# A change to a kernel

A Trainium2 kernel in raw Bass. Each change is traced through the code before it is run; then its result is given, and at the end why.

## The inputs

From the reference program:

~~~python
kernel_name = 'mk_seq_postln_d1_jaxref_r8_e687d2'
_drawn_inputs = setup_inputs
def setup_inputs(seed: int=0):
    np.random.seed(seed)
    _w = jnp.asarray
    def _L0_attn_setup():
        import jax, jax.numpy as jnp
        import numpy as np
        DIM = 128
        HEADS = 16
        HEAD_DIM = DIM // HEADS
        FEAT = 32
        B, N = (4, 512)
        def _elu1(x):
            return jnp.where(x > 0, x + 1.0, jnp.exp(x))
        key = jax.random.key(seed)
        k_x, k_qkv, k_proj, k_wo, k_bo = jax.random.split(key, 5)
        x = jax.random.normal(k_x, (B, N, DIM), dtype=jnp.float32)
        w_qkv = jax.random.normal(k_qkv, (DIM, 3 * DIM), dtype=jnp.float32) * (1.0 / np.sqrt(DIM))
        proj_matrix = jax.random.normal(k_proj, (HEADS, HEAD_DIM, FEAT), dtype=jnp.float32) * (1.0 / np.sqrt(HEAD_DIM))
        w_out = jax.random.normal(k_wo, (DIM, DIM), dtype=jnp.float32) * (1.0 / np.sqrt(DIM))
        b_out = jax.random.normal(k_bo, (DIM,), dtype=jnp.float32) * 0.01
        return {'x': x, 'w_qkv': w_qkv, 'proj_matrix': proj_matrix, 'w_out': w_out, 'b_out': b_out}
    _L0_attn_in = _L0_attn_setup()
    def _L0_ffn_setup():
        import jax, jax.numpy as jnp
        import numpy as np
        B, S, H, F, E = (4, 256, 128, 512, 8)
        key = jax.random.key(seed)
        ks = jax.random.split(key, 8)
        s = 1.0 / np.sqrt(H)
        sf = 1.0 / np.sqrt(F)
        return {'x': jax.random.normal(ks[0], (B, S, H), jnp.float32), 'wr': jax.random.uniform(ks[1], (H, E), jnp.float32, -s, s), 'br': jax.random.uniform(ks[2], (E,), jnp.float32, -s, s), 'w1': jax.random.uniform(ks[3], (E, H, F), jnp.float32, -s, s), 'b1': jax.random.uniform(ks[4], (E, F), jnp.float32, -s, s), 'w2': jax.random.uniform(ks[5], (E, F, H), jnp.float32, -sf, sf), 'b2': jax.random.uniform(ks[6], (E, H), jnp.float32, -sf, sf)}
    _L0_ffn_in = _L0_ffn_setup()
    _d = {'L0_attn_x': _L0_attn_in['x'], 'L0_attn_w_qkv': _L0_attn_in['w_qkv'], 'L0_attn_proj_matrix': _L0_attn_in['proj_matrix'], 'L0_attn_w_out': _L0_attn_in['w_out'], 'L0_attn_b_out': _L0_attn_in['b_out'], 'L0_ffn_wr': _L0_ffn_in['wr'], 'L0_ffn_br': _L0_ffn_in['br'], 'L0_ffn_w1': _L0_ffn_in['w1'], 'L0_ffn_b1': _L0_ffn_in['b1'], 'L0_ffn_w2': _L0_ffn_in['w2'], 'L0_ffn_b2': _L0_ffn_in['b2']}
    _x0 = _d['L0_attn_x']
    _d['L0_attn_x'] = jax.random.normal(jax.random.fold_in(jax.random.key(seed), 1), (4, 1024, 128), dtype=_x0.dtype)
    del _x0
    return _d
def setup_inputs(seed=0):
    import zlib
    import numpy as np
    out = dict(_drawn_inputs(seed))
    spreads = {}
    factors = {'L0_ffn_b1': 3.144}
    for name, (base, spread) in spreads.items():
        noise = np.random.default_rng([zlib.crc32(name.encode()), seed]).standard_normal(out[name].shape)
        drawn = base * np.exp(spread * noise) if base else spread * noise
        out[name] = jnp.asarray(drawn.astype(out[name].dtype))
    for name, factor in factors.items():
        out[name] = (out[name] * factor).astype(out[name].dtype)
    return out
~~~

## The kernel

This version passes the check below. Parts that the changes do not touch are left out, as marked.

~~~python
from contextlib import ExitStack
import concourse.bass as bass
from concourse import mybir
F32 = mybir.dt.float32
F32R = mybir.dt.float32r
BF16 = mybir.dt.bfloat16
I32 = mybir.dt.int32
U32 = mybir.dt.uint32
ALU = mybir.AluOpType
ACT = mybir.ActivationFunctionType
AX = mybir.AxisListType
ENG = mybir.EngineType
P = 128
LN_EPS = 1e-5
DEN_EPS = 1e-8
def build(nc, x, w_qkv, proj, w_out, b_out, wr, br, w1, b1, w2, b2, out):
    B, N, D = x.shape
    H, HD, F = proj.shape
    E, _, FF = w1.shape
    T = B * N // P
    TB = N // P
    GT = 4
    G = T // GT
    NF = H * F
    C = NF // P
    HC = H // C
    CD = HC * HD
    FC = FF // P
    NT = T + E - 1
    CAP = B * N + P
    RW = D + 4
    NO_TOKEN = 1 << 20
# ... lines 33 to 36 left out
    sorted_rows = nc.dram_tensor("sorted_rows", [E * CAP, RW], F32, kind="Internal").ap()
    ctx = ExitStack()
    with ctx:
        def sb(name, shape, dt=F32):
            return ctx.enter_context(nc.sbuf_tensor(name, shape, dt))
        def sem(name):
            return ctx.enter_context(nc.semaphore(name))
        pair = [ctx.enter_context(nc.psum_tensor(f"pair{i}", [P, 1024], F32)) for i in range(3)]
        bank = [pair[i // 2][:, (i % 2) * 512:(i % 2 + 1) * 512] for i in range(6)]
        bank += [ctx.enter_context(nc.psum_tensor(f"bank{i}", [P, 512], F32)) for i in range(6, 8)]
        ident = sb("ident", [P, P])
        before = sb("before", [P, P], BF16)
# ... lines 49 to 61 left out
        block_mask = sb("block_mask", [P, 2 * D])
        ones_kv = sb("ones_kv", [P, CD])
        den_eps = sb("den_eps", [P, 1])
# ... lines 65 to 71 left out
        WB = 6
        w1_slot = sb("w1_slot", [P, WB, FF])
        WX = FF + D + FC
# ... lines 75 to 83 left out
        KB = 4
        kfeat = sb("kfeat", [P, KB, NF])
        VB = 2 * GT
        vals = sb("vals", [P, VB, D + E])
        x_score = sb("x_score", [P, T, E])
        kvT = sb("kvT", [P, 2 * D])
        kv_diag = sb("kv_diag", [P, B * 2 * D])
        QB = 3
        XR = 4
        qexp = sb("qexp", [P, QB, 512])
        qfeat = sb("qfeat", [P, 2, C, 512])
        den_inv = sb("den_inv", [P, 2, 512])
        newton = sb("newton", [P, 512])
        attnT = sb("attnT", [P, 2, GT * P])
        res = sb("res", [P, 2, GT, D])
        stats = sb("stats", [P, GT, 6])
        mean_var = sb("mean_var", [P, 2, GT, 2])
        var_eps = sb("var_eps", [P, 2, GT])
        rstd = sb("rstd", [P, 2, GT])
        shift = sb("shift", [P, 2, GT])
        x1 = sb("x1", [P, XR, GT, RW])
        mid_score = sb("mid_score", [P, 2, GT, E])
# ... lines 106 to 120 left out
        kept = sb("kept", [1, E - 1])
        base = sb("base", [1, 1])
        tiles_end = sb("tiles_end", [1, E + 1])
        jump = sb("jump", [1, E - 1])
# ... lines 125 to 133 left out
        PR = 8
        PC = 3
        NPF = E * CAP // (P * PR * PC)
        assert NPF * P * PR * PC == E * CAP
        pad_rows = sb("pad_rows", [P, PR, RW])
        XS = 12
        NY = 4
        xs = sb("xs", [P, XS, RW])
        RB = 4
        NP = (NT + 1) // 2
# ... lines 144 to 157 left out
        zeroed = sem("zeroed")
# ... lines 159 to 188 left out
        xb_done = sem("xb_done")
        q_pre = sem("q_pre")
        q_exp = sem("q_exp")
        q_done = sem("q_done")
        attn_pre = sem("attn_pre")
        log_ready = sem("log_ready")
        inv_ready = sem("inv_ready")
        newton_ready = sem("newton_ready")
        rden_ready = sem("rden_ready")
        attnT_ready = sem("attnT_ready")
        out_pre = sem("out_pre")
        res_ready = sem("res_ready")
        stats_ready = sem("stats_ready")
        mv_ready = sem("mv_ready")
        ve_ready = sem("ve_ready")
        rstd_ready = sem("rstd_ready")
        shift_ready = sem("shift_ready")
        number_ready = sem("number_ready")
        x1_ready = sem("x1_ready")
# ... lines 208 to 235 left out
        TAB_A, TAB_B = 14, 16
        def reach(eng, s, count):
            if not isinstance(count, int) or count > 0:
                eng.wait_ge(s, count)
        def offset(eng, kind, table, t, most):
            if t == 0:
                eng.wait_ge(tab_step, TAB_A)
            if t == NA:
                eng.wait_ge(tab_step, TAB_A + TAB_B)
            return nc.values_load(table[0:1, t:t + 1], engines=(kind,), min_val=0, max_val=most,
                                  skip_runtime_bounds_check_because="made on the chip from counts that add up")
        def product(out, weights, moving, spans, start=True):
            for w, m in ((0, 0), (0, 1), (1, 0)):
                for to, of in spans:
                    last = nc.tensor.matmul(out[:, to], weights[:, w, :], moving[:, m, of], start=(start and w + m == 0), stop=(w == 1))
            return last
        HALF = NF // 2
        UT, UB = T // 2, TB // 2
# ... lines 254 to 258 left out
        def kvT_pair(b):
            return ((b + 1) * TB + 4) % 3 if b < B - 1 else 2
# ... lines 261 to 263 left out
        num_bank, den_bank = bank[3], bank[6]
# ... lines 265 to 267 left out
        GA = 5
        NA = -((E * (P - 1) - GA * GT * P) // P)
        FIRST_PART = 2
        PARTS = 5
# ... lines 272 to 274 left out
        def _(sp):
            sp.dma_start(wqkv_sb[:, :], w_qkv).then_inc(const_in, 16)
            sp.dma_start(proj_sb[:, :], proj.rearrange("h d f -> (h d) f")).then_inc(const_in, 16)
            def load_x(g):
                sp.dma_start(x_all[:, g * GT:(g + 1) * GT, :], x_groups[g]).then_inc(x_loaded[g], 16)
# ... lines 280 to 290 left out
            def prefill(n):
                sp.dma_start(empty_rows[n], pad_rows[:, :, :].rearrange("p r w -> p (r w)").unsqueeze(1).to_broadcast([P, PC, PR * RW])
                             ).then_inc(prefilled, 16)
# ... lines 294 to 301 left out
            def load_rows(t):
                reach(sp, xs_turned, t - XS + 1)
                if t >= XS:
                    sp.wait_ge(stored[t % NY], 16 * ((t - XS) // NY + 1))
                at = offset(sp, ENG.SP, row_tab, t, E * CAP - P)
                sp.dma_start(xs[:, t % XS, :], sorted_rows[bass.ds(at, P), :]).then_inc(xs_loaded[t % XS], 16)
                reach(sp, hid_pre, t - WB + 1)
                at = offset(sp, ENG.SP, e_tab, t, (E - 1) * FF)
                sp.dma_start(w1_slot[:, t % WB, :], w1_pieces[bass.ds(at, FF), :].rearrange("(p c) d -> p (c d)", c=FC)
                             ).then_inc(w1_loaded[t % WB], 16)
            for i in range(XR):
# ... lines 313 to 320 left out
        def _(pool):
            g_ = nc.gpsimd
            g_.memset(ident[:, :], 1.0).then_inc(zeroed, 1)
            g_.memset(before[:, :], 1.0).then_inc(zeroed, 1)
            g_.memset(head_mask[:, :], 1.0).then_inc(zeroed, 1)
            g_.memset(ones_bf[:, :], 1.0)
            g_.memset(ones_kv[:, :], 1.0)
            g_.memset(mean_of[:, :], 1.0 / D)
            g_.memset(den_eps[:, :], DEN_EPS)
            g_.memset(zero[:, :], 0.0)
            g_.memset(minus_one[:, :], -1.0)
            g_.memset(share[:, :], 1.0 / P)
            g_.memset(block_mask[:, :], 1.0).then_inc(zeroed, 1)
            g_.memset(onehot[:, :, :], 0.0)
            g_.memset(minus_half[:, :], -0.5)
            g_.memset(x1[:, :, :, :], 0.0).then_inc(zeroed, 1)
            g_.memset(pad_rows[:, :, :], 0.0).then_inc(zeroed, 1)
            g_.memset(ones_e[:, :], 1.0)
            g_.memset(tiles_end[:, :], 0.0)
            pool.wait_ge(zeroed, 6)
            g_.affine_select(out=ident[:, :], in_=ident[:, :], compare_op=ALU.is_equal, fill=0.0, base=0,
                             pattern=[[-1, P]], channel_multiplier=1)
            g_.affine_select(out=before[:, :], in_=before[:, :], compare_op=ALU.is_gt, fill=0.0, base=0,
                             pattern=[[1, P]], channel_multiplier=-1)
            g_.affine_select(out=head_mask[:, :], in_=head_mask[:, :], compare_op=ALU.is_ge, fill=0.0, base=0,
                             pattern=[[-HD, H]], channel_multiplier=1).then_inc(zeroed, 1)
            g_.affine_select(out=block_mask[:, :], in_=block_mask[:, :], compare_op=ALU.is_ge, fill=0.0, base=0,
                             pattern=[[0, 2 * C], [-F, HC], [0, HD]], channel_multiplier=1).then_inc(zeroed, 1)
            pool.wait_ge(zeroed, 8)
            g_.affine_select(out=head_mask[:, :], in_=head_mask[:, :], compare_op=ALU.is_ge, fill=0.0, base=HD - 1,
                             pattern=[[HD, H]], channel_multiplier=-1)
            g_.affine_select(out=block_mask[:, :], in_=block_mask[:, :], compare_op=ALU.is_ge, fill=0.0, base=F - 1,
                             pattern=[[0, 2 * C], [F, HC], [0, HD]], channel_multiplier=-1)
            g_.iota(expert_no[:, :], pattern=[[1, E]], base=0, channel_multiplier=0, allow_small_or_imprecise_dtypes=True)
            g_.iota(region[:, :], pattern=[[CAP, E]], base=0, channel_multiplier=0, allow_small_or_imprecise_dtypes=True)
            g_.iota(next_row[:, :], pattern=[[CAP, E]], base=0, channel_multiplier=0, allow_small_or_imprecise_dtypes=True)
            g_.iota(tile_no[:, :], pattern=[[1, NT]], base=0, channel_multiplier=0, allow_small_or_imprecise_dtypes=True)
            g_.iota(region_up[:, :], pattern=[[CAP, E]], base=1 - P, channel_multiplier=0, allow_small_or_imprecise_dtypes=True)
            g_.iota(pad_rows[:, :, D:D + 1].bitcast(I32), pattern=[[0, PR], [0, 1]], base=NO_TOKEN, channel_multiplier=0).then_inc(pool_consts, 1)
            def residual_base(g):
                tiles = slice(g * GT, (g + 1) * GT)
                if g == 0:
                    pool.wait_ge(const_in, 16 * 7)
                pool.wait_ge(x_turned, (g + 1) * GT)
                g_.tensor_tensor(x_all[:, tiles, :], x_all[:, tiles, :],
                                 bout_sb[:, :].unsqueeze(1).to_broadcast([P, GT, D]), ALU.add).then_inc(xb_done, 1)
                at = g * GT % VB
                pool.wait_ge(v_ready, (g + 1) * GT)
                pool.wait_ge(wout_ready, 2)
                g_.tensor_tensor(x_score[:, tiles, :], vals[:, at:at + GT, D:D + E],
                                 bout_score[:, :].unsqueeze(1).to_broadcast([P, GT, E]), ALU.add).then_inc(xw_ready, 1)
            def inverse_deviation(g):
                par = g % 2
                pool.wait_ge(ve_ready, g + 1)
                reach(pool, x1_ready, g - 1)
                g_.tensor_tensor(rstd[:, par, :], var_eps[:, par, :], minus_half[:, :], ALU.pow).then_inc(rstd_ready, 1)
            def token_numbers(g):
                ring = g % XR
                if g >= XR:
                    pool.wait_ge(scattered[ring], 16 * GT * (g // XR))
                g_.iota(x1[:, ring, :, D:D + 1].bitcast(I32), pattern=[[P, GT], [0, 1]], base=g * GT * P,
                        channel_multiplier=1).then_inc(number_ready, 1)
            def scatter(g, tiles):
                ring = g % XR
                pool.wait_ge(dest_ready, g + 1)
                pool.wait_ge(x1_ready, g + 1)
                pool.wait_ge(number_ready, g + 1)
                if g == 0:
                    pool.wait_ge(prefilled, 16 * NPF)
                for i in tiles:
                    g_.indirect_dma_start(out=sorted_rows, out_offset=bass.IndirectOffsetOnAxis(ap=dest[:, ring, i:i + 1], axis=0),
                                          in_=x1[:, ring, i, :], in_offset=None).then_inc(scattered[ring], 16)
            def group_step(s):
                if 0 <= s - 2 < G:
                    token_numbers(s - 2)
                    inverse_deviation(s - 2)
                if 0 <= s - 3 < G:
                    scatter(s - 3, range(GT))
            last_token = pool.to_reg(B * N - 1)
            def inverse_deviations(j):
                n = min(2, NT - 2 * j)
                pool.wait_ge(ve3_ready, j + 1)
                reach(pool, y_ready, 2 * (j - 1))
                g_.tensor_tensor(rstd3[:, j % 2, 0:n], ve3[:, j % 2, 0:n], minus_half[:, 0:n], ALU.pow).then_inc(rstd3_ready, 1)
            def store(t):
                pool.wait_ge(y_ready, t + 1)
                g_.indirect_dma_start(out=out_rows, out_offset=bass.IndirectOffsetOnAxis(ap=xs[:, t % XS, D:D + 1].bitcast(I32), axis=0),
                                      in_=y[:, t % NY, :], in_offset=None, bounds_check=last_token,
                                      oob_is_err=False).then_inc(stored[t % NY], 16)
            def tile_step(s):
                if s == NT - 1:
                    inverse_deviations(s // 2)
                if 0 <= s - 2 < NT:
                    store(s - 2)
                if s % 2 == 1 and 0 <= s < NT - 1:
                    inverse_deviations(s // 2)
# ... lines 417 to 433 left out
            for i in range(NY):
                pool.wait_ge(stored[i], 16 * len(range(i, NT, NY)))
        @block.tensor
        def _(pe):
# ... lines 438 to 440 left out
            for i in range(2):
                nc.tensor.transpose(bank[0][:, i * P:(i + 1) * P], wqkv_sb[:, i * D:(i + 1) * D], ident[:, :]).then_inc(w_turned, 1)
            mm(bank[3][:, 0:E], mean_of[:, :], wr_sb[:, :], start=True, stop=True).then_inc(wr_mean, 1)
            nc.tensor.transpose(bank[4][:, 0:P], wout_sb[:, 0:D], ident[:, :]).then_inc(wout_turned, 1)
            pe.wait_ge(b1_in, 16)
# ... lines 446 to 448 left out
            for i in (1, 0):
                mm(bank[1 + i][:, :], wT[:, i, :], proj_diag[:, :, :].rearrange("p h f -> p (h f)"),
                   start=True, stop=True).then_inc(w_feat_pre, 1)
            pe.wait_ge(woutT_ready, 1)
            pe.wait_ge(wr_mid_ready, 1)
            mm(bank[5][:, 0:E], woutT[:, :], wr_mid[:, :], start=True, stop=True)
            mm(bank[5][:, E:2 * E], bout_col[:, :].to_broadcast([P, P]), wr_mid[:, :], start=True, stop=True).then_inc(wout_pre, 1)
            def turn_pair(u):
                pe.wait_ge(x_loaded[2 * u // GT], 16)
                reach(pe, xT_low, u)
                for t in (2 * u, 2 * u + 1):
                    nc.tensor.transpose(xT_bank[:, t % 2 * P:(t % 2 + 1) * P], x_all[:, t, :], ident[:, :]).then_inc(x_turned, 1)
# ... lines 461 to 473 left out
            def add_kv(t):
# ... lines 475 to 479 left out
                for a in range(2):
                    for k in range(C):
                        heads = slice(k * CD, (k + 1) * CD)
                        last = mm(kv_bank[heads, a * P:(a + 1) * P], ones_kv[:, :] if a else vals[:, t % VB, heads],
                                  kfeat[:, t % KB, k * P:(k + 1) * P],
                                  start=(t % TB == 0 and a == 0), stop=(t % TB == TB - 1), skip_group_check=True)
                last.then_inc(kv_added, 1)
            def turn_kv(b):
                pe.wait_ge(kvT_kept, b + 1)
                pe.wait_ge(k_done, min((b + 1) * TB + 2, T))
                for a in range(2):
                    last = nc.tensor.transpose(kvT_part[kvT_pair(b)][:, a * P:(a + 1) * P], kvT[:, a * P:(a + 1) * P], ident[:, :])
                last.then_inc(kvT_turned, 1)
            for u in range(-2, UT + 3):
                if u > UB and u % UB == 2:
# ... lines 495 to 503 left out
            def q_chunk(g, k):
                n = g * C + k
                reach(pe, q_done, n - QB + 1)
                mm(q_bank[n % QB][:, :], ones_bf[:, :], share[:, :].to_broadcast([P, 512]), start=True, stop=False)
                product(q_bank[n % QB], wq_part[:, :, k * P:(k + 1) * P], xT_all[:, :, g * 512:(g + 1) * 512],
                        [(slice(0, 512), slice(0, 512))], start=False).then_inc(q_pre, 1)
            def attend(g):
                b = g * GT // TB
                pe.wait_ge(q_done, C * (g + 1))
                pe.wait_ge(kv_kept, B)
                reach(pe, attnT_ready, g)
                for a in range(2):
                    for k in range(C):
                        heads = slice(k * CD, (k + 1) * CD)
                        at = (b * 2 + a) * D + k * CD
                        last = mm((den_bank, num_bank)[a == 0][heads, :], kv_diag[:, at:at + CD], qfeat[:, g % 2, k, :],
                                  start=True, stop=True, skip_group_check=True)
                last.then_inc(attn_pre, 1)
            def project(g):
                pe.wait_ge(attnT_ready, g + 1)
                reach(pe, res_ready, g)
                reach(pe, mid_ready, g)
                for i in range(GT):
                    last = mm(o_tiles[:, i // 2, i % 2, :], attnT[:, g % 2, i * P:(i + 1) * P], wout_sb[:, :],
                              start=True, stop=True)
                last.then_inc(out_pre, 1)
            def ranks(g):
                pe.wait_ge(onehot_ready, g + 1)
                reach(pe, next_ready, g)
                reach(pe, row_ready, g)
                slots = s_bank[:, 64:64 + (GT + 1) * E]
                mm(slots, before[:, :], onehot[:, :, :].rearrange("p i e -> p (i e)"), start=True, stop=False)
                for i in range(GT):
                    last = mm(s_bank[:, 64 + (i + 1) * E:64 + (GT + 1) * E], ones_bf[:, :],
                              onehot[:, i:i + 1, :].to_broadcast([P, GT - i, E]), start=False, stop=(i == GT - 1))
                last.then_inc(rank_pre, 1)
            def group_step(s):
                if s < G:
                    q_chunk(s, 0)
                    q_chunk(s, 1)
                if 0 <= s - 3 < G:
                    ranks(s - 3)
                if s < G:
                    q_chunk(s, 2)
                if 0 <= s - 2 < G:
                    project(s - 2)
                if s < G:
                    q_chunk(s, 3)
                if 0 <= s - 1 < G:
                    attend(s - 1)
            w_at = {}
            def weights_of(t):
                w_at[t] = offset(pe, ENG.PE, w_tab, t, (E - 1) * WX)
                if t == 0:
                    pe.wait_ge(ffn_in, 16 * (FC + 1))
            def turn(t):
                pe.wait_ge(xs_loaded[t % XS], 16 * (t // XS + 1))
                reach(pe, xsT_ready, t)
                nc.tensor.transpose(xs_bank[:, 0:P], xs[:, t % XS, 0:D], ident[:, :]).then_inc(xs_turned, 1)
            def up(t):
                pe.wait_ge(xsT_ready, t + 1)
                pe.wait_ge(w1_loaded[t % WB], 16 * (t // WB + 1))
                reach(pe, hT_ready, FC * (t - 1))
                for k in range(FC):
                    last = mm(h_bank[t % 2][:, k * P:(k + 1) * P], w1_slot[:, t % WB, k * P:(k + 1) * P], xsT[:, t % 2, :],
                              start=True, stop=True)
                last.then_inc(hid_pre, 1)
            def down(t):
                if t == 0:
                    pe.wait_ge(attnT_ready, G)
                if t == 2:
                    pe.wait_ge(res_ready, G)
                    pe.wait_ge(mid_ready, G)
                reach(pe, yx_ready, t - 3)
                for k in range(FC):
                    pe.wait_ge(hT_ready, FC * t + k + 1)
                    last = mm(y_bank[t % 4][:, 0:D], hT[:, t % 2, k * P:(k + 1) * P],
                              w2_sb[:, bass.ds(w_at[t] + k * D, D)], start=(k == 0), stop=(k == FC - 1))
                last.then_inc(y_pre, 1)
            def tile_step(s):
                if s + 2 < NT:
                    turn(s + 2)
                if 0 <= s + 1 < NT:
                    up(s + 1)
                if s + 2 < NT:
                    weights_of(s + 2)
                if 0 <= s < NT:
                    down(s)
            for s in range(G):
                group_step(s)
            ranks(G - 3)
            attend(G - 1)
            project(G - 2)
            tile_step(-2)
            project(G - 1)
            tile_step(-1)
            ranks(G - 2)
            for s in range(NT):
                tile_step(s)
                if s == 1:
                    ranks(G - 1)
        @block.scalar
        def _(act):
            a_ = nc.scalar
            a_.preload_act_table_set("natural_log_exp_and_others")
            act.wait_ge(w_turned, 2)
            a_.copy(wT[:, :, :].rearrange("p a b -> p (a b)"), bank[0][:, 0:2 * P]).then_inc(w_turn_kept, 1)
            act.wait_ge(wout_turned, 1)
            a_.copy(woutT[:, :], bank[4][:, 0:P]).then_inc(woutT_ready, 1)
            a_.copy(wkv_part[:, 0, NF:NF + D], wqkv_sb[:, 2 * D:3 * D]).then_inc(w_high, 1)
            for i in (1, 0):
                act.wait_ge(w_feat_pre, 2 - i)
                a_.copy((wq_part, wkv_part)[i][:, 0, 0:NF], bank[1 + i][:, :]).then_inc(w_high, 1)
            act.wait_ge(pool_consts, 1)
            def keep_xT(u):
                act.wait_ge(x_turned, 2 * u + 2)
                a_.copy(xT_all[:, 0, 2 * u * P:(2 * u + 2) * P], xT_bank[:, 0:2 * P]).then_inc(xT_high, 1)
            def exp_keys(t):
                act.wait_ge(kv_pre, t + 1)
                reach(act, k_done, t - 2)
                e = kexp[:, t % 3, :].rearrange("p (a f) -> p a f", a=2)
                if t % 2:
                    a_.activation(e, keys[t % 3], ACT.Relu, bias=zero[:, :], scale=-1.0).then_inc(k_neg, 1)
                    act.wait_ge(k_neg, t // 2 + 1)
                    a_.activation(kexp[:, t % 3, :], kexp[:, t % 3, :], ACT.Exp, bias=zero[:, :], scale=-1.0).then_inc(k_exp, 1)
                else:
                    a_.activation(e, keys[t % 3], ACT.Exp).then_inc(k_exp, 1)
            def keep_values(t):
                if t >= VB:
                    act.wait_ge(kv_added, t - VB + 1)
                    act.wait_ge(xw_ready, (t - VB) // GT + 1)
                a_.copy(vals[:, t % VB, :], values[t % 3]).then_inc(v_ready, 1)
            def keep_kvT(b):
                act.wait_ge(kv_added, (b + 1) * TB)
                reach(act, kvT_turned, b)
                a_.copy(kvT[:, :], kv_bank[:, 0:2 * P]).then_inc(kvT_kept, 1)
            for u in range(-2, UT + 2):
                if u > UB and u % UB == 1:
# ... lines 642 to 647 left out
                    keep_xT(u + 2)
            def exp_q(g, k):
                n = g * C + k
                act.wait_ge(q_pre, n + 1)
                reach(act, q_done, n - QB + 1)
                a_.activation(qexp[:, n % QB, :], q_bank[n % QB][:, :], ACT.Exp, bias=minus_one[:, :]).then_inc(q_exp, 1)
            def inverse(g):
                act.wait_ge(attn_pre, g + 1)
                reach(act, rden_ready, g - 1)
                a_.activation(den_inv[:, g % 2, :], den_bank[:, :], ACT.Ln, bias=den_eps[:, :]).then_inc(log_ready, 1)
                act.wait_ge(log_ready, g + 1)
                a_.activation(den_inv[:, g % 2, :], den_inv[:, g % 2, :], ACT.Exp, bias=zero[:, :], scale=-1.0).then_inc(inv_ready, 1)
            def layer_norm(g):
                par = g % 2
                act.wait_ge(shift_ready, g + 1)
                act.wait_ge(number_ready, g + 1)
                for i in range(GT):
                    last = a_.activation(x1[:, g % XR, i, 0:D], res[:, par, i, :], ACT.Identity,
                                         bias=shift[:, par, i:i + 1], scale=rstd[:, par, i:i + 1])
                last.then_inc(x1_ready, 1)
            def group_step(s):
                if s < G:
                    exp_q(s, 0)
                    exp_q(s, 1)
                if s < G:
                    exp_q(s, 2)
                if s < G:
                    exp_q(s, 3)
                if 0 <= s - 1 < G:
                    inverse(s - 1)
                if 0 <= s - 2 < G:
                    layer_norm(s - 2)
            w_at = {}
            def tile_step(s):
                if s + 2 < NT:
                    t = s + 2
                    act.wait_ge(xs_turned, t + 1)
                    reach(act, hid_pre, t - 1)
                    a_.copy(xsT[:, t % 2, :], xs_bank[:, 0:P]).then_inc(xsT_ready, 1)
                    w_at[t] = offset(act, ENG.Activation, w_tab, t, (E - 1) * WX)
                if 0 <= s + 1 < NT:
                    t = s + 1
                    if t == 0:
                        act.wait_ge(b1_ready, 1)
                        act.wait_ge(attn_pre, G)
                    reach(act, y_pre, t - 1)
                    act.wait_ge(hid_pre, t + 1)
                    for k in range(FC):
                        a_.activation(hT[:, t % 2, k * P:(k + 1) * P], h_bank[t % 2][:, k * P:(k + 1) * P], ACT.Gelu,
                                      bias=w2_sb[:, bass.ds(w_at[t] + (FF + D + k), 1)]).then_inc(hT_ready, 1)
            for s in range(G):
                group_step(s)
            inverse(G - 1)
            layer_norm(G - 2)
            tile_step(-2)
            tile_step(-1)
            layer_norm(G - 1)
            for s in range(NT):
                tile_step(s)
        @block.vector
        def _(dve):
            v = nc.vector
            dve.wait_ge(pool_consts, 1)
# ... lines 711 to 732 left out
            def low_part(u):
                cols = slice(2 * u * P, (2 * u + 2) * P)
                dve.wait_ge(xT_high, u + 1)
                v.tensor_tensor(xT_all[:, 1, cols], xT_bank[:, 0:2 * P], xT_all[:, 0, cols].bitcast(F32),
                                ALU.subtract).then_inc(xT_low, 1)
            def features(t):
# ... lines 739 to 744 left out
                if t > TB and t % TB == 4:
                    keep_kv(t // TB - 1)
                reach(dve, kv_added, t - KB + 1)
                dve.wait_ge(v_ready, t + 1)
                if t % 2:
# ... lines 750 to 752 left out
            def keep_kv(b):
                dve.wait_ge(kvT_turned, b + 1)
                v.tensor_tensor(kv_diag[:, b * 2 * D:(b + 1) * 2 * D], kvT_part[kvT_pair(b)], block_mask[:, :],
                                ALU.mult).then_inc(kv_kept, 1)
            for u in range(-2, UT):
# ... lines 758 to 760 left out
                if u + 2 < UT:
                    low_part(u + 2)
            keep_kv(B - 1)
            def q_features(g, k):
                n = g * C + k
                dve.wait_ge(q_exp, n + 1)
                reach(dve, attn_pre, g - 1)
                v.scalar_tensor_tensor(qfeat[:, g % 2, k, :], q_bank[n % QB][:, :], 1.0, qexp[:, n % QB, :],
                                       ALU.max, ALU.min).then_inc(q_done, 1)
            def normalise_attn(g):
                dve.wait_ge(inv_ready, g + 1)
                v.scalar_tensor_tensor(newton[:, :], den_bank[:, :], DEN_EPS, den_inv[:, g % 2, :],
                                       ALU.add, ALU.mult).then_inc(newton_ready, 1)
                dve.wait_ge(newton_ready, g + 1)
                v.scalar_tensor_tensor(newton[:, :], newton[:, :], 2.0, den_inv[:, g % 2, :],
                                       ALU.subtract, ALU.mult).then_inc(rden_ready, 1)
                dve.wait_ge(rden_ready, g + 1)
                reach(dve, out_pre, g - 1)
                v.scalar_tensor_tensor(attnT[:, g % 2, :], num_bank[:, :], -1.0, newton[:, :],
                                       ALU.mult, ALU.mult).then_inc(attnT_ready, 1)
            def residual(g):
                par = g % 2
                dve.wait_ge(out_pre, g + 1)
                dve.wait_ge(xb_done, g + 1)
                reach(dve, x1_ready, g - 1)
                v.tensor_tensor(res[:, par, :, :].rearrange("p (a i) d -> p a i d", a=2), o_tiles[:, :, :, 0:D],
                                x_all[:, g * GT:(g + 1) * GT, :].rearrange("p (a i) d -> p a i d", a=2), ALU.add).then_inc(res_ready, 1)
                dve.wait_ge(xw_ready, g + 1)
                v.tensor_tensor(mid_score[:, par, :, :].rearrange("p (a i) d -> p a i d", a=2), o_tiles[:, :, :, D:D + E],
                                x_score[:, g * GT:(g + 1) * GT, :].rearrange("p (a i) d -> p a i d", a=2),
                                ALU.add).then_inc(mid_ready, 1)
                dve.wait_ge(res_ready, g + 1)
                for i in range(GT):
                    last = v.bn_stats(stats[:, i, :], res[:, par, i, :])
                last.then_inc(stats_ready, 1)
                dve.wait_ge(stats_ready, g + 1)
                for i in range(GT):
                    last = v.bn_aggr(mean_var[:, par, i, :], stats[:, i, :])
                last.then_inc(mv_ready, 1)
                dve.wait_ge(mv_ready, g + 1)
                v.tensor_scalar(var_eps[:, par, :], mean_var[:, par, :, 1], LN_EPS, None, ALU.add).then_inc(ve_ready, 1)
            def shift_of(g):
                par = g % 2
                dve.wait_ge(rstd_ready, g + 1)
                reach(dve, x1_ready, g - 1)
                v.scalar_tensor_tensor(shift[:, par, :], mean_var[:, par, :, 0], -1.0, rstd[:, par, :],
                                       ALU.mult, ALU.mult).then_inc(shift_ready, 1)
            def route(g):
                par = g % 2
                dve.wait_ge(rstd_ready, g + 1)
                dve.wait_ge(mid_ready, g + 1)
                v.tensor_tensor(scaled[:, :, :], mid_score[:, par, :, :], rstd[:, par, :].unsqueeze(2).to_broadcast([P, GT, E]),
                                ALU.mult).then_inc(scaled_ready, 1)
                dve.wait_ge(scaled_ready, g + 1)
                v.tensor_tensor(score[:, :, :], scaled[:, :, :],
                                br_sb[:, :].unsqueeze(1).to_broadcast([P, GT, E]), ALU.add).then_inc(score_ready, 1)
                dve.wait_ge(score_ready, g + 1)
                for i in range(GT):
                    last = v.max(top[:, i, :], score[:, i, :])
                last.then_inc(top_ready, 1)
                dve.wait_ge(top_ready, g + 1)
                for i in range(GT):
                    last = v.max_index(top_at[:, i, :], top[:, i, :], score[:, i, :])
                last.then_inc(top_at_ready, 1)
                dve.wait_ge(top_at_ready, g + 1)
                v.tensor_tensor(onehot[:, 0:GT, :], expert_no[:, :].unsqueeze(1).to_broadcast([P, GT, E]),
                                top_at[:, :, 0:1].to_broadcast([P, GT, E]), ALU.is_equal).then_inc(onehot_ready, 1)
            def rows(g):
                ring = g % XR
                dve.wait_ge(rank_pre, g + 1)
                if g:
                    dve.wait_ge(next_ready, g)
                slots = s_bank[:, 64:64 + (GT + 1) * E].rearrange("p (i e) -> p i e", e=E)
                v.tensor_tensor(row_of[:, :, :], slots[:, 0:GT, :], next_row[:, :].unsqueeze(1).to_broadcast([P, GT, E]),
                                ALU.add).then_inc(row_ready, 1)
                dve.wait_ge(row_ready, g + 1)
                v.tensor_tensor(next_row[:, :], slots[:, GT, :], next_row[:, :], ALU.add).then_inc(next_ready, 1)
                v.tensor_tensor(row_pick[:, :, :], row_of[:, :, :], onehot[:, 0:GT, :], ALU.mult).then_inc(pick_ready, 1)
                dve.wait_ge(pick_ready, g + 1)
                if g >= XR:
                    dve.wait_ge(scattered[ring], 16 * GT * (g // XR))
                with nc.allow_low_precision(reason="row numbers are exact integers"):
                    v.tensor_reduce(dest[:, ring, :], row_pick[:, :, :], AX.X, ALU.add).then_inc(dest_ready, 1)
            def group_step(s):
                if 0 <= s - 2 < G:
                    normalise_attn(s - 2)
                if s < G:
                    q_features(s, 0)
                    q_features(s, 1)
                    q_features(s, 2)
                if 0 <= s - 2 < G:
                    residual(s - 2)
                if 0 <= s - 3 < G:
                    rows(s - 3)
                if s < G:
                    q_features(s, 3)
                if 0 <= s - 2 < G:
                    shift_of(s - 2)
                    route(s - 2)
            done = [0]
            def then(ins):
                done[0] += 1
                ins.then_inc(tab_step, 1)
                dve.wait_ge(tab_step, done[0])
            def tiles_of_experts(start):
                then(v.tensor_tensor(used_i[:, :], next_row[0:1, :], start[0:1, :], ALU.subtract))
                then(v.tensor_scalar(tiles_i[:, :], used_i[:, :], P.bit_length() - 1, None, ALU.arith_shift_right))
                then(v.tensor_copy(tiles_f[:, :], tiles_i[:, :]))
            def ends_passed(tiles, n):
                then(v.tensor_tensor(past[:, tiles, :], tile_no[:, tiles].unsqueeze(2).to_broadcast([1, n, E - 1]),
                                     tiles_end[:, 1:E].unsqueeze(1).to_broadcast([1, n, E - 1]), ALU.is_ge))
            def experts_of_tiles(tiles, n):
                then(v.tensor_reduce(t_expert[:, tiles], past[:, tiles, :], AX.X, ALU.add))
                then(v.tensor_tensor(past_jump[:, tiles, :], past[:, tiles, :],
                                     jump[:, :].unsqueeze(1).to_broadcast([1, n, E - 1]), ALU.mult))
                then(v.tensor_reduce(t_jump[:, tiles], past_jump[:, tiles, :], AX.X, ALU.add))
            def weights_of_tiles(tiles):
                then(v.tensor_scalar(e_tab[:, tiles], t_expert[:, tiles], float(FF), None, ALU.mult))
                then(v.tensor_scalar(w_tab[:, tiles], t_expert[:, tiles], float(WX), None, ALU.mult))
            def first_tables():
                tiles = slice(0, NA)
                dve.wait_ge(next_ready, GA)
                tiles_of_experts(region)
                then(v.tensor_tensor_scan(tiles_end[:, 1:E + 1], ones_e[:, :], tiles_f[:, :], 0.0, ALU.mult, ALU.add))
                then(v.tensor_scalar(tiles_end[:, :], tiles_end[:, :], float(NA), None, ALU.min))
                then(v.tensor_tensor(first_tiles[:, :], tiles_end[:, 1:E + 1], tiles_end[:, 0:E], ALU.subtract))
                then(v.tensor_scalar(jump[:, :], first_tiles[:, 0:E - 1], -float(P), float(CAP), ALU.mult, ALU.add))
                ends_passed(tiles, NA)
                experts_of_tiles(tiles, NA)
                then(v.scalar_tensor_tensor(row_tab[:, tiles], tile_no[:, tiles], float(P), t_jump[:, tiles], ALU.mult, ALU.add))
                weights_of_tiles(tiles)
                assert done[0] == TAB_A
# ... lines 893 to 913 left out
            def residual_of_tile(t):
# ... lines 915 to 923 left out
                if par or t == NT - 1:
                    j, n = t // 2, par + 1
                    dve.wait_ge(mv3_ready, t + 1)
                    reach(dve, rstd3_ready, j - 1)
                    v.tensor_scalar(ve3[:, j % 2, 0:n], mv3[:, ring + 1 - n:ring + 1, 1], LN_EPS, None, ALU.add).then_inc(ve3_ready, 1)
            def normalise_tile(t):
                ring = t % RB
                dve.wait_ge(rstd3_ready, t // 2 + 1)
                if t >= NY:
                    dve.wait_ge(stored[t % NY], 16 * (t // NY))
                v.tensor_scalar(y[:, t % NY, :], res3[:, ring, :], mv3[:, ring, 0:1], rstd3[:, t // 2 % 2, t % 2:t % 2 + 1],
                                ALU.subtract, ALU.mult).then_inc(y_ready, 1)
            def tile_step(s):
                if s + 2 < NT:
                    if s + 2 == 0:
                        dve.wait_ge(ffn_in, 16 * (FC + 1))
                    w_at[s + 2] = offset(dve, ENG.DVE, w_tab, s + 2, (E - 1) * WX)
                if 0 <= s < NT:
                    residual_of_tile(s)
                if 2 <= s < NT and s % 2 == 0:
                    normalise_tile(s - 2)
                    normalise_tile(s - 1)
                if s == NT:
                    normalise_tile(s - 1)
            for s in range(G):
                group_step(s)
            normalise_attn(G - 2)
            first_tables()
            residual(G - 2)
            normalise_attn(G - 1)
            rows(G - 3)
            shift_of(G - 2)
            route(G - 2)
            tile_step(-2)
            tile_step(-1)
            residual(G - 1)
            rows(G - 2)
            shift_of(G - 1)
            route(G - 1)
            for s in range(NT + 1):
                tile_step(s)
                if s == 1:
                    rows(G - 1)
                if FIRST_PART <= s < FIRST_PART + PARTS:
                    last_tables(s - FIRST_PART)
_INS = ['L0_attn_x', 'L0_attn_w_qkv', 'L0_attn_proj_matrix', 'L0_attn_w_out', 'L0_attn_b_out', 'L0_ffn_wr',
        'L0_ffn_br', 'L0_ffn_w1', 'L0_ffn_b1', 'L0_ffn_w2', 'L0_ffn_b2']
_OUTS = [((4, 1024, 128), 'float32')]
def kernel(**inputs):
# ... lines 973 to 978 left out
    for name in _INS:
        a = _np.ascontiguousarray(inputs[name])
        arrays[f"in_{name}_dram"] = a
        args.append(nc.dram_tensor(f"in_{name}_dram", a.shape, _mybir.dt.from_np(a.dtype), kind="ExternalInput").ap())
    for i, (shape, dtype) in enumerate(_OUTS):
        dt = _mybir.dt.from_np(_np.dtype(dtype))
        args.append(nc.dram_tensor(f"out_{i}_dram", shape, dt, kind="ExternalOutput").ap())
# ... lines 986 to 990 left out
~~~

## The check

Each version is built for the chip and then run in the instruction-level simulator with its race detector on. The run must end, and the outputs must be finite and agree with the reference within bounds. A version can fail by a data race, a semaphore race, a deadlock, NaN or inf, wrong values, a read of memory that it has not written, or a refusal by the build. The simulator fills memory that was never written with NaN and refuses most reads of bytes that still belong to an earlier tile.

## Change 1, to the kernel above

~~~diff
--- before.py
+++ after.py
@@ -92,8 +92,9 @@
         XR = 4
         qexp = sb("qexp", [P, QB, 512])
         qfeat = sb("qfeat", [P, 2, C, 512])
-        den_inv = sb("den_inv", [P, 2, 512])
-        newton = sb("newton", [P, 512])
+        den_inv = sb("den_inv", [P, 2, P])
+        newton = sb("newton", [P, P])
+        spread = sb("spread", [P, P])
         attnT = sb("attnT", [P, 2, GT * P])
         res = sb("res", [P, 2, GT, D])
         stats = sb("stats", [P, GT, 6])
@@ -195,6 +196,7 @@
         inv_ready = sem("inv_ready")
         newton_ready = sem("newton_ready")
         rden_ready = sem("rden_ready")
+        den_spread = sem("den_spread")
         attnT_ready = sem("attnT_ready")
         out_pre = sem("out_pre")
         res_ready = sem("res_ready")
@@ -331,26 +333,33 @@
             g_.memset(minus_one[:, :], -1.0)
             g_.memset(share[:, :], 1.0 / P)
             g_.memset(block_mask[:, :], 1.0).then_inc(zeroed, 1)
+            g_.memset(spread[:, :], 1.0).then_inc(zeroed, 1)
             g_.memset(onehot[:, :, :], 0.0)
             g_.memset(minus_half[:, :], -0.5)
             g_.memset(x1[:, :, :, :], 0.0).then_inc(zeroed, 1)
             g_.memset(pad_rows[:, :, :], 0.0).then_inc(zeroed, 1)
             g_.memset(ones_e[:, :], 1.0)
             g_.memset(tiles_end[:, :], 0.0)
-            pool.wait_ge(zeroed, 6)
+            pool.wait_ge(zeroed, 7)
             g_.affine_select(out=ident[:, :], in_=ident[:, :], compare_op=ALU.is_equal, fill=0.0, base=0,
                              pattern=[[-1, P]], channel_multiplier=1)
             g_.affine_select(out=before[:, :], in_=before[:, :], compare_op=ALU.is_gt, fill=0.0, base=0,
                              pattern=[[1, P]], channel_multiplier=-1)
             g_.affine_select(out=head_mask[:, :], in_=head_mask[:, :], compare_op=ALU.is_ge, fill=0.0, base=0,
                              pattern=[[-HD, H]], channel_multiplier=1).then_inc(zeroed, 1)
-            g_.affine_select(out=block_mask[:, :], in_=block_mask[:, :], compare_op=ALU.is_ge, fill=0.0, base=0,
-                             pattern=[[0, 2 * C], [-F, HC], [0, HD]], channel_multiplier=1).then_inc(zeroed, 1)
-            pool.wait_ge(zeroed, 8)
+            g_.affine_select(out=block_mask[:, 0:D], in_=block_mask[:, 0:D], compare_op=ALU.is_ge, fill=0.0, base=0,
+                             pattern=[[0, C], [-F, HC], [0, HD]], channel_multiplier=1).then_inc(zeroed, 1)
+            g_.affine_select(out=block_mask[:, D:2 * D], in_=block_mask[:, D:2 * D], compare_op=ALU.is_ge, fill=0.0, base=0,
+                             pattern=[[P, C], [0, 2], [-F, H]], channel_multiplier=1).then_inc(zeroed, 1)
+            g_.affine_select(out=spread[:, :], in_=spread[:, :], compare_op=ALU.is_equal, fill=0.0, base=0,
+                             pattern=[[0, 1], [-1, H], [0, HD]], channel_multiplier=1).then_inc(zeroed, 1)
+            pool.wait_ge(zeroed, 11)
             g_.affine_select(out=head_mask[:, :], in_=head_mask[:, :], compare_op=ALU.is_ge, fill=0.0, base=HD - 1,
                              pattern=[[HD, H]], channel_multiplier=-1)
-            g_.affine_select(out=block_mask[:, :], in_=block_mask[:, :], compare_op=ALU.is_ge, fill=0.0, base=F - 1,
-                             pattern=[[0, 2 * C], [F, HC], [0, HD]], channel_multiplier=-1)
+            g_.affine_select(out=block_mask[:, 0:D], in_=block_mask[:, 0:D], compare_op=ALU.is_ge, fill=0.0, base=F - 1,
+                             pattern=[[0, C], [F, HC], [0, HD]], channel_multiplier=-1)
+            g_.affine_select(out=block_mask[:, D:2 * D], in_=block_mask[:, D:2 * D], compare_op=ALU.is_ge, fill=0.0, base=F - 1,
+                             pattern=[[-P, C], [0, 2], [F, H]], channel_multiplier=-1)
             g_.iota(expert_no[:, :], pattern=[[1, E]], base=0, channel_multiplier=0, allow_small_or_imprecise_dtypes=True)
             g_.iota(region[:, :], pattern=[[CAP, E]], base=0, channel_multiplier=0, allow_small_or_imprecise_dtypes=True)
             g_.iota(next_row[:, :], pattern=[[CAP, E]], base=0, channel_multiplier=0, allow_small_or_imprecise_dtypes=True)
@@ -512,13 +521,23 @@
                 pe.wait_ge(q_done, C * (g + 1))
                 pe.wait_ge(kv_kept, B)
                 reach(pe, attnT_ready, g)
-                for a in range(2):
-                    for k in range(C):
-                        heads = slice(k * CD, (k + 1) * CD)
-                        at = (b * 2 + a) * D + k * CD
-                        last = mm((den_bank, num_bank)[a == 0][heads, :], kv_diag[:, at:at + CD], qfeat[:, g % 2, k, :],
-                                  start=True, stop=True, skip_group_check=True)
+                for k in range(C):
+                    heads = slice(k * CD, (k + 1) * CD)
+                    at = b * 2 * D + k * CD
+                    mm(num_bank[heads, :], kv_diag[:, at:at + CD], qfeat[:, g % 2, k, :],
+                       start=True, stop=True, skip_group_check=True)
+                for k in range(C):
+                    at = (b * 2 + 1) * D + k * CD
+                    for i in range(GT):
+                        last = mm(den_bank[i * CD:(i + 1) * CD, 0:P], kv_diag[:, at:at + CD], qfeat[:, g % 2, k, i * P:(i + 1) * P],
+                                  start=(k == 0), stop=(k == C - 1), skip_group_check=True)
                 last.then_inc(attn_pre, 1)
+            def spread_inverse(g):
+                pe.wait_ge(rden_ready, g + 1)
+                for i in range(GT):
+                    rows_of_tile = slice(i * CD, (i + 1) * CD)
+                    last = mm(den_bank[:, i * P:(i + 1) * P], spread[rows_of_tile, :], newton[rows_of_tile, :], start=True, stop=True)
+                last.then_inc(den_spread, 1)
             def project(g):
                 pe.wait_ge(attnT_ready, g + 1)
                 reach(pe, res_ready, g)
@@ -541,6 +560,8 @@
                 if s < G:
                     q_chunk(s, 0)
                     q_chunk(s, 1)
+                if 0 <= s - 2 < G:
+                    spread_inverse(s - 2)
                 if 0 <= s - 3 < G:
                     ranks(s - 3)
                 if s < G:
@@ -592,9 +613,11 @@
             for s in range(G):
                 group_step(s)
             ranks(G - 3)
+            spread_inverse(G - 2)
             attend(G - 1)
             project(G - 2)
             tile_step(-2)
+            spread_inverse(G - 1)
             project(G - 1)
             tile_step(-1)
             ranks(G - 2)
@@ -654,7 +677,7 @@
             def inverse(g):
                 act.wait_ge(attn_pre, g + 1)
                 reach(act, rden_ready, g - 1)
-                a_.activation(den_inv[:, g % 2, :], den_bank[:, :], ACT.Ln, bias=den_eps[:, :]).then_inc(log_ready, 1)
+                a_.activation(den_inv[:, g % 2, :], den_bank[:, 0:P], ACT.Ln, bias=den_eps[:, :]).then_inc(log_ready, 1)
                 act.wait_ge(log_ready, g + 1)
                 a_.activation(den_inv[:, g % 2, :], den_inv[:, g % 2, :], ACT.Exp, bias=zero[:, :], scale=-1.0).then_inc(inv_ready, 1)
             def layer_norm(g):
@@ -767,16 +790,18 @@
                 reach(dve, attn_pre, g - 1)
                 v.scalar_tensor_tensor(qfeat[:, g % 2, k, :], q_bank[n % QB][:, :], 1.0, qexp[:, n % QB, :],
                                        ALU.max, ALU.min).then_inc(q_done, 1)
-            def normalise_attn(g):
+            def inverse_of_den(g):
                 dve.wait_ge(inv_ready, g + 1)
-                v.scalar_tensor_tensor(newton[:, :], den_bank[:, :], DEN_EPS, den_inv[:, g % 2, :],
+                reach(dve, den_spread, g)
+                v.scalar_tensor_tensor(newton[:, :], den_bank[:, 0:P], DEN_EPS, den_inv[:, g % 2, :],
                                        ALU.add, ALU.mult).then_inc(newton_ready, 1)
                 dve.wait_ge(newton_ready, g + 1)
                 v.scalar_tensor_tensor(newton[:, :], newton[:, :], 2.0, den_inv[:, g % 2, :],
                                        ALU.subtract, ALU.mult).then_inc(rden_ready, 1)
-                dve.wait_ge(rden_ready, g + 1)
+            def normalise_attn(g):
+                dve.wait_ge(den_spread, g + 1)
                 reach(dve, out_pre, g - 1)
-                v.scalar_tensor_tensor(attnT[:, g % 2, :], num_bank[:, :], -1.0, newton[:, :],
+                v.scalar_tensor_tensor(attnT[:, g % 2, :], num_bank[:, :], -1.0, den_bank[:, :],
                                        ALU.mult, ALU.mult).then_inc(attnT_ready, 1)
             def residual(g):
                 par = g % 2
@@ -843,9 +868,12 @@
                     v.tensor_reduce(dest[:, ring, :], row_pick[:, :, :], AX.X, ALU.add).then_inc(dest_ready, 1)
             def group_step(s):
                 if 0 <= s - 2 < G:
+                    inverse_of_den(s - 2)
+                if s < G:
+                    q_features(s, 0)
+                if 0 <= s - 2 < G:
                     normalise_attn(s - 2)
                 if s < G:
-                    q_features(s, 0)
                     q_features(s, 1)
                     q_features(s, 2)
                 if 0 <= s - 2 < G:
@@ -947,11 +975,13 @@
                     normalise_tile(s - 1)
             for s in range(G):
                 group_step(s)
+            inverse_of_den(G - 2)
             normalise_attn(G - 2)
             first_tables()
             residual(G - 2)
+            inverse_of_den(G - 1)
+            rows(G - 3)
             normalise_attn(G - 1)
-            rows(G - 3)
             shift_of(G - 2)
             route(G - 2)
             tile_step(-2)
~~~

### Trace

1. Hunks in order.
 - `den_inv` becomes [P, 2, P], `newton` becomes [P, P], and `spread` [P, P] is new. SBUF shrinks.
 - `den_spread` is a new semaphore.
 - Pool gains one memset with an increment. `block_mask` is cut in halves with two patterns, `spread` is selected, and the waits become 7 and 11.
 - `attend` keeps the numerator in `num_bank`, and packs the denominator into `den_bank[i*CD:(i+1)*CD, 0:P]`.
 - `spread_inverse` is new and writes all of `den_bank`. It is placed in `group_step` and in the tail.
 - ACT's Ln reads `den_bank[:, 0:P]`.
 - DVE splits `normalise_attn` into `inverse_of_den` and `normalise_attn`, and reorders them with `q_features` and `rows(G - 3)`.

2. Constants: H=16, HD=8, F=32, NF=512, C=4, HC=4, CD=32, GT=4, T=32, TB=8, G=8.

3. Do the `zeroed` counts agree? Memsets with increments are ident, before, head_mask, block_mask, spread, x1 and pad_rows, which is 7. The first selects add head_mask 1, block_mask 2 and spread 1, which is 11. `pool.wait_ge(zeroed, 11)` therefore covers all of them. Both second selects on `block_mask` follow that wait, and `pool_consts` follows them. Any wait on `zeroed` in left-out lines cannot be judged.

4. Is the new right half of `block_mask` correct? Its columns are (k, r, h) with counts 4·2·16=128. The first select keeps 128k + p − 32h ≥ 0, the second 31 − 128k + 32h − p ≥ 0. So feature 128k+p belongs to head h. For k=1, p=40 the feature is 168, and head 5 is kept. Chunk k's 32 columns hold 16 heads twice. `kvT`'s right half was made with `ones_kv`, so every column of a chunk carries the same feature sum. The mask is sound.

5. Denominator matmuls: K=128 and M=32, output partitions 0:32, 32:64, 64:96 and 96:128, columns 0:128. For k=0 each has start=True, then k=1..3 accumulate. Do the four open groups in one bank clear each other? The Trainium skill's PSUM page gives the zero region as bank × written quadrant, and each i has its own quadrant. They do not disturb each other. Row 32i+h, repeated at 32i+16+h, holds the denominator of head h for tile i. All 128 partitions are written before Ln and before `newton` read them.

6. Reuse of `den_bank`, g=0. Ln reads it, then `inv_ready`=1. DVE reads it into `newton`, then waits `newton_ready` 1, and the second operation increments `rden_ready` to 1. `pe.wait_ge(rden_ready, g + 1)` orders the PE overwrite after both readers. `attend(1)` waits `attnT_ready` 1, so it follows `normalise_attn(0)`. For g=7 the same waits are 8, 8 and 7. No race between PE and the other engines appears here.

7. Reuse of `newton`: `reach(dve, den_spread, g)` holds the g=1 write until PE has finished the matmuls of g=0. The increment is on the last matmul, and matmuls complete in order. `den_inv` still rotates by parity, with `reach(act, rden_ready, g - 1)`.

8. Can the new order deadlock? At s=2 DVE runs `inverse_of_den(0)`, whose `inv_ready` comes from ACT's step 1. Then comes `q_features(2, 0)`, needing PE chunk 8. PE chunks 8 and 9 need `q_done` 6 and 7, already reached in step 1. PE then runs `spread_inverse(0)`, and DVE's `normalise_attn(0)` proceeds. PE chunk 10 needs `q_done` 8, incremented by q_features already. At s=7 the numbers shift by 20 with the same slack. In the tail, `spread_inverse(6)` meets `inverse_of_den(6)` before `normalise_attn(6)`, and `attend(7)` follows. `rows(5)` needs rank 5, issued before both. `inverse_of_den(7)` needs `attend(7)`, also earlier than `tile_step(-2)` on PE. `first_tables` needs `next_ready` 5, met by rows(0..4) in the loop. No cycle is visible.

9. What does `spread` contain? It is filled with 1, then kept where `is_equal` holds for base 0, `pattern=[[0, 1], [-1, H], [0, HD]]`, `channel_multiplier=1`. The value is p − h, with h in 0..15. Row p=5 keeps columns 40..47. Row p=15 keeps 120..127. Row p=16 has no equal h, nor has row 32 or 96. Rows 16..127 are all zero. Zero rows 16..31 are harmless, since the denominators there are duplicates.

10. Follow that through `spread_inverse`. For i=0 the weights are rows 0..31, and the result is the inverse repeated over each head's eight partitions. For i=1 the slice is rows 32..63, all zero, so columns 128..255 become 0. For i=2 and i=3 rows 64..95 and 96..127 are zero too. No other printed line writes `spread`. `attnT` = −num × 0 is then zero for three of every four tiles. Their attention disappears from `res` and `mid_score`, which changes layer norm inputs and expert choices. The values remain finite.

11. Are the operands of the new normalising instruction legal? It takes `num_bank` (`bank[3]`) and `den_bank` (`bank[6]`), both PSUM tensors. The Trainium skill's PSUM page allows at most one PSUM tensor input to a VectorE instruction, and says the second reads as zeros with no error. On that account even tile 0 loses its attention. Whether a builder check refuses it cannot be settled from the printed lines.

12. Do the four spreading matmuls collide? Their operands start at partitions 0, 32, 64 and 96, so they are four row tiles. All write 128 partitions of the same bank. The TensorE and PSUM pages warn that different row tiles can overlap and then collide in one bank, even at disjoint columns. There is no wait between them. This is a possible bank conflict; in-order completion does not remove the overlap. Whether the race detector models it is not shown.

13. Remaining places: `rows(G - 3)` moved before `normalise_attn(G - 1)` keeps its own waits. The new matmul widths are within a bank: 128 columns each, four pieces filling 512. Nothing further opens.

14. Weighing. The zero rows of `spread` are certain on every schedule and need no special machine rule: tiles 1..3 of each group lose their attention. The double PSUM input is a second certain fault, silent by the skill, or a build refusal if checked. The row-tile conflict is a third, dependent on its being detected. The best supported forecast is a run that ends with finite but wrong outputs.

Verdict before the run: it gives wrong values (chance of passing: 3 in 100).

### Result

The version was refused by the build.

~~~text
AssertionError: scalar_tensor_tensor: in0 and in1 cannot both be in PSUM; an instruction reads at most one non-scalar input from PSUM (copy one to SBUF first)
  line 730, in build: @block.vector
  line 977, in _: group_step(s)
  line 875, in group_step: normalise_attn(s - 2)
  line 804, in normalise_attn: v.scalar_tensor_tensor(attnT[:, g % 2, :], num_bank[:, :], -1.0, den_bank[:, :],
~~~

## Trying a fix

Step 11 found it: `scalar_tensor_tensor` takes `num_bank` as in0 and `den_bank` as in1, both PSUM. One of the two must be copied to SBUF first; the numerator can be, and `attnT` has room. Steps 9, 10 and 12 name two further faults, mended with one 128-row selector block per tile.

~~~diff
--- before.py
+++ after.py
@@ -95,5 +95,5 @@
         den_inv = sb("den_inv", [P, 2, P])
         newton = sb("newton", [P, P])
-        spread = sb("spread", [P, P])
+        spread = sb("spread", [P, GT * P])
         attnT = sb("attnT", [P, 2, GT * P])
         res = sb("res", [P, 2, GT, D])
@@ -198,4 +198,5 @@
         rden_ready = sem("rden_ready")
         den_spread = sem("den_spread")
+        num_kept = sem("num_kept")
         attnT_ready = sem("attnT_ready")
         out_pre = sem("out_pre")
@@ -353,5 +354,5 @@
                              pattern=[[P, C], [0, 2], [-F, H]], channel_multiplier=1).then_inc(zeroed, 1)
             g_.affine_select(out=spread[:, :], in_=spread[:, :], compare_op=ALU.is_equal, fill=0.0, base=0,
-                             pattern=[[0, 1], [-1, H], [0, HD]], channel_multiplier=1).then_inc(zeroed, 1)
+                             pattern=[[-CD, GT], [-1, H], [0, HD]], channel_multiplier=1).then_inc(zeroed, 1)
             pool.wait_ge(zeroed, 11)
             g_.affine_select(out=head_mask[:, :], in_=head_mask[:, :], compare_op=ALU.is_ge, fill=0.0, base=HD - 1,
@@ -536,6 +537,5 @@
                 pe.wait_ge(rden_ready, g + 1)
                 for i in range(GT):
-                    rows_of_tile = slice(i * CD, (i + 1) * CD)
-                    last = mm(den_bank[:, i * P:(i + 1) * P], spread[rows_of_tile, :], newton[rows_of_tile, :], start=True, stop=True)
+                    last = mm(den_bank[:, i * P:(i + 1) * P], spread[:, i * P:(i + 1) * P], newton[:, :], start=True, stop=True)
                 last.then_inc(den_spread, 1)
             def project(g):
@@ -800,7 +800,9 @@
                                        ALU.subtract, ALU.mult).then_inc(rden_ready, 1)
             def normalise_attn(g):
+                reach(dve, out_pre, g - 1)
+                v.tensor_copy(attnT[:, g % 2, :], num_bank[:, :]).then_inc(num_kept, 1)
+                dve.wait_ge(num_kept, g + 1)
                 dve.wait_ge(den_spread, g + 1)
-                reach(dve, out_pre, g - 1)
-                v.scalar_tensor_tensor(attnT[:, g % 2, :], num_bank[:, :], -1.0, den_bank[:, :],
+                v.scalar_tensor_tensor(attnT[:, g % 2, :], attnT[:, g % 2, :], -1.0, den_bank[:, :],
                                        ALU.mult, ALU.mult).then_inc(attnT_ready, 1)
             def residual(g):
~~~

The product then reads one PSUM tensor, and `num_kept` orders the copy before it. The selector keeps p = 32i + h, so each tile picks its own inverses over 128 rows of one row tile. `den_inv`, `newton` and `spread` take 896 columns against 1536 before. The risk lies in left-out waits on `zeroed`, in `mm`'s handling of fp32, and in `normalise_attn(7)`, which now waits behind `turn(0)`. The printed order supports a pass. Chance of passing: 83 in 100.

The patched version passed the check.

The build accepts the patched version and the check passes; it was not run on a chip. The patch cures the fault: the multiplying instruction has one PSUM input left. It gives up little: a further DVE pass over 512 columns per group, and a wider `spread`. The patched run tested the copy into `attnT` and the 128-row selector together, so it proves neither alone. ScalarE could make an SBUF copy instead.

## Why change 1 failed

The rule that decides is the Trainium skill's PSUM page: a VectorE instruction takes at most one tensor input from PSUM. The immediate -1.0 is no tensor. Before the change the multiplier was `newton[:, :]`, an SBUF tensor, which kept the instruction legal. The build stops when the vector block traces `group_step(2)`, the first step with `0 <= s - 2`, and so calls `normalise_attn(0)`.

On a chip. The build refuses this version, so no program exists and nothing reaches a chip.

The trace in hindsight. Step 11 found the right instruction and rule, then left the build open: whether a check refuses it "cannot be settled from the printed lines". Step 14 ranked wrong values first. Both operands were visibly PSUM, the check lists refusals by the build, and such a refusal precedes any value.

The second fault, steps 9 and 10, follows from `pattern=[[0, 1], [-1, H], [0, HD]]`. No run showed its effect. The patched version does not have it: `[-CD, GT]` adds an offset of 32 per tile, and the matmul uses `spread[:, i * P:(i + 1) * P]`. That form also takes all 128 partitions of `newton`, so the four row tiles of step 12 are gone too; a conflict there was not run.

To carry over. When a change moves a VectorE operand from an SBUF tensor to a PSUM bank, trace both tensor inputs to their allocations. If both are in PSUM, forecast the build's refusal ahead of any fault in the values.
